# A change to a kernel

A Trainium2 kernel in Tile for eight cores. Each change is traced through the code before it is run; then its result is given, and at the end why.

## The reference

~~~python
import numpy as np
import jax
import jax.numpy as jnp
def _softmax(x, axis=-1):
    return jax.nn.softmax(x, axis=axis)
def _gelu(x):
    return jax.nn.gelu(x, approximate=True)
def _silu(x):
    return jax.nn.silu(x)
def _sigmoid(x):
    return jax.nn.sigmoid(x)
def _layernorm(x, axis=-1, eps=1e-05):
    m = jnp.mean(x, axis=axis, keepdims=True)
    v = jnp.var(x, axis=axis, keepdims=True)
    return (x - m) / jnp.sqrt(v + eps)
def _scatter_add(tgt, idx, src, axis=0):
    return tgt.at[idx].add(src)
def _segment_sum(src, seg, n):
    return jax.ops.segment_sum(src, seg, n)
kernel_name = 'mk_seq_postln_d1_jaxref_r8_d03870'
def setup_float32(seed: int=0):
    np.random.seed(seed)
    _w = jnp.asarray
    def _L0_attn_setup():
        import jax, jax.numpy as jnp
        import numpy as np
        import math
        D_MODEL = 128
        NUM_HEADS = 16
        HEAD = D_MODEL // NUM_HEADS
        EPS = 1e-05
        def _layernorm(x, w, b):
            mean = jnp.mean(x, axis=-1, keepdims=True)
            var = jnp.var(x, axis=-1, keepdims=True)
            return (x - mean) * w / jnp.sqrt(var + EPS) + b
        key = jax.random.key(0)
        ks = jax.random.split(key, 5)
        x = jax.random.normal(ks[0], (2, 256, D_MODEL), dtype=jnp.float32)
        wq = jax.random.uniform(ks[1], (NUM_HEADS, D_MODEL, HEAD), dtype=jnp.float32) * 0.02
        wk = jax.random.uniform(ks[2], (NUM_HEADS, D_MODEL, HEAD), dtype=jnp.float32) * 0.02
        wv = jax.random.uniform(ks[3], (NUM_HEADS, D_MODEL, HEAD), dtype=jnp.float32) * 0.02
        wo = jax.random.uniform(ks[4], (D_MODEL, D_MODEL), dtype=jnp.float32) * 0.02
        ln_w = jnp.ones((D_MODEL,), dtype=jnp.float32)
        ln_b = jnp.zeros((D_MODEL,), dtype=jnp.float32)
        return {'x': x, 'ln_w': ln_w, 'ln_b': ln_b, 'wq': wq, 'wk': wk, 'wv': wv, 'wo': wo}
    _L0_attn_in = _L0_attn_setup()
    def _L0_ffn_setup():
        import jax, jax.numpy as jnp
        import numpy as np
        ALPHA = 1.0
        key = jax.random.key(0)
        ks = jax.random.split(key, 7)
        B, S, IN, OUT = (8, 1024, 128, 128)
        RANK, DDIM, UDIM = (4, 100, 50)
        return {'hidden_states': jax.random.normal(ks[0], (B, S, IN), dtype=jnp.float32), 'W': jax.random.normal(ks[1], (OUT, IN), dtype=jnp.float32) * 0.02, 'b': jax.random.normal(ks[2], (OUT,), dtype=jnp.float32) * 0.02, 'lora_down': jax.random.normal(ks[3], (RANK, DDIM), dtype=jnp.float32) * 0.1, 'lora_up': jax.random.normal(ks[4], (UDIM, RANK), dtype=jnp.float32) * 0.1, 'down_aux': jax.random.normal(ks[5], (DDIM, IN), dtype=jnp.float32) * 0.03, 'up_aux': jax.random.normal(ks[6], (OUT, UDIM), dtype=jnp.float32) * 0.03}
    _L0_ffn_in = _L0_ffn_setup()
    _d = {'L0_attn_x': _L0_attn_in['x'], 'L0_attn_ln_w': _L0_attn_in['ln_w'], 'L0_attn_ln_b': _L0_attn_in['ln_b'], 'L0_attn_wq': _L0_attn_in['wq'], 'L0_attn_wk': _L0_attn_in['wk'], 'L0_attn_wv': _L0_attn_in['wv'], 'L0_attn_wo': _L0_attn_in['wo'], 'L0_ffn_W': _L0_ffn_in['W'], 'L0_ffn_b': _L0_ffn_in['b'], 'L0_ffn_lora_down': _L0_ffn_in['lora_down'], 'L0_ffn_lora_up': _L0_ffn_in['lora_up'], 'L0_ffn_down_aux': _L0_ffn_in['down_aux'], 'L0_ffn_up_aux': _L0_ffn_in['up_aux']}
    _x0 = _d['L0_attn_x']
    _d['L0_attn_x'] = jax.random.normal(jax.random.fold_in(jax.random.key(0), 1), (32, 256, 128), dtype=_x0.dtype)
    del _x0
    return _d
def reference_float32(L0_attn_x, L0_attn_ln_w, L0_attn_ln_b, L0_attn_wq, L0_attn_wk, L0_attn_wv, L0_attn_wo, L0_ffn_W, L0_ffn_b, L0_ffn_lora_down, L0_ffn_lora_up, L0_ffn_down_aux, L0_ffn_up_aux):
    def _L0_attn_ref(x, ln_w, ln_b, wq, wk, wv, wo):
        import jax, jax.numpy as jnp
        import numpy as np
        import math
        D_MODEL = 128
        NUM_HEADS = 16
        HEAD = D_MODEL // NUM_HEADS
        EPS = 1e-05
        def _layernorm(x, w, b):
            mean = jnp.mean(x, axis=-1, keepdims=True)
            var = jnp.var(x, axis=-1, keepdims=True)
            return (x - mean) * w / jnp.sqrt(var + EPS) + b
        y = _layernorm(x, ln_w, ln_b)
        seq_len = y.shape[-2]
        q = jnp.einsum('bsd,hde->bhse', y, wq)
        k = jnp.einsum('bsd,hde->bhse', y, wk)
        v = jnp.einsum('bsd,hde->bhse', y, wv)
        scores = jnp.einsum('bhse,bhte->bhst', q, k) / math.sqrt(HEAD)
        causal = jnp.triu(jnp.full((seq_len, seq_len), -jnp.inf, dtype=scores.dtype), k=1)
        scores = scores + causal
        weights = jax.nn.softmax(scores, axis=-1)
        attn = jnp.einsum('bhst,bhte->bshe', weights, v)
        attn = attn.reshape(*attn.shape[:-2], -1)
        out = attn @ wo
        return out + x
    def _L0_ffn_ref(hidden_states, W, b, lora_down, lora_up, down_aux, up_aux):
        import jax, jax.numpy as jnp
        import numpy as np
        ALPHA = 1.0
        lilora_weight = up_aux @ (lora_up @ (lora_down @ down_aux))
        base = jnp.einsum('bsi,oi->bso', hidden_states, W) + b
        delta = jnp.einsum('bsi,oi->bso', hidden_states, lilora_weight)
        return base + ALPHA * delta
    x = L0_attn_x
    x = _layernorm(x + _L0_attn_ref(x, L0_attn_ln_w, L0_attn_ln_b, L0_attn_wq, L0_attn_wk, L0_attn_wv, L0_attn_wo), axis=-1)
    x = _layernorm(x + _L0_ffn_ref(x, L0_ffn_W, L0_ffn_b, L0_ffn_lora_down, L0_ffn_lora_up, L0_ffn_down_aux, L0_ffn_up_aux), axis=-1)
    return x
_drawn_inputs = setup_float32
def setup_float32(seed=0):
    import zlib
    import numpy as np
    out = dict(_drawn_inputs(seed))
    spreads = {'L0_attn_ln_w': (1.0, 0.6), 'L0_attn_ln_b': (0.0, 0.8)}
    factors = {'L0_attn_wq': 8.0,
     'L0_attn_wk': 8.0,
     'L0_attn_wv': 8.0,
     'L0_attn_wo': 8.0,
     'L0_ffn_b': 8.553,
     'L0_ffn_lora_down': 3.965,
     'L0_ffn_lora_up': 4.372,
     'L0_ffn_down_aux': 3.672,
     'L0_ffn_up_aux': 4.074}
    for name, (base, spread) in spreads.items():
        noise = np.random.default_rng([zlib.crc32(name.encode()), seed]).standard_normal(out[name].shape)
        drawn = base * np.exp(spread * noise) if base else spread * noise
        out[name] = jnp.asarray(drawn.astype(out[name].dtype))
    for name, factor in factors.items():
        out[name] = (out[name] * factor).astype(out[name].dtype)
    return out
def setup_inputs():
    return {k: jnp.asarray(v).astype(jnp.bfloat16) for k, v in setup_float32(0).items()}
def reference(**inputs):
    out = reference_float32(**{k: v.astype(jnp.float32) for k, v in inputs.items()})
    return jax.tree.map(lambda v: v.astype(jnp.bfloat16), out)
~~~

## The kernel

This version passes the check below.

~~~python
import concourse.bass as bass
import concourse.tile as tile
from concourse import mybir
from concourse.libnrt import PhysicalAddress, logical_to_physical_core_id
from concourse.replica_groups import get_dma_mask_from_physical
F32 = mybir.dt.float32
BF16 = mybir.dt.bfloat16
AF = mybir.ActivationFunctionType
ALU = mybir.AluOpType
ENG = mybir.EngineType
P = 128
NB = 4
S = 256
D = 128
H = 16
E = 8
EPS = 1e-5
PAIRS = (False, True, True, False)
GROUPS = [list(range(8))]
REC_MIN, REC_MAX = 1e-33, 1e20
def input_shard_spec():
    return {}
def _route(arm):
    rank = arm.logical % 8
    root = logical_to_physical_core_id(arm.logical - rank, arm.node_id_4)
    pa = PhysicalAddress.from_phys(root, node_id=arm.node_id_4)
    mask = None if rank == 0 else get_dma_mask_from_physical(int(arm) % 128, root)
    return rank, pa, mask
ORDER = """
ident kz1 va2 ident2 cmat warm0 va0 hmj kz0 va1 warm1 va3 hm warm3 kz2 warm4 warm8 kz3 x0 a00st warm2 a01st r00ln
warm6 r00ex lnw lnwf wq wqs qzz2 xh00 r01ln warm7 r01ex xh01 warm5 wk wks lnb lnbf tpx01 qzz3 x1 a1st tpx00 warm9
warm10 xT00 r1ln xT01 wv r1ex mq00 mk00 warm11 nm1 q00 x2 k0v0_0 warm12 xh1 k0v2_0 z0 mq01 mv00 k0v1_0 x3 mk01 mv01
k0v3_0 warm13 q01 k0v2_1 wo z1 sc000 k0v3_1 k0v1_1 vaug00 a2st k0v0_1 warm14 pt000 tpx1 sc001 xT1 a3st mq1 pt001 mk1
pm000 sc010 k1 ffw vaug01@DVE r2ln kv1_1 q1 sc011 r2ex bbc pt010 nm2 nm3 pm001 kv0_1 xh2@DVE mv1 ff0 av000 vaug1
kv2_1 pt011 tpx2 sc012 ff1 pm010 kv3_1 z1h1 ff2 av001 xT2 pt012 xh3 sc013 ff3 z1h0 mq2 av010 pm011 pt013 q2 sc100
woc pm012 z1_2 mk2 ff4 pt100 sc101 z2_2 pm013 ff5 av012 z3_2 k2 pt101 av011 pm100 sc110 kv0_2 tpx3 av013 kv1_2 pt110
xT3 sc111 pm101 onw0 z0_2 mq3 mk3 pt111 mv2 sc112 kv2_2 q3 pm110 k3 tpw0 kv3_2 av100 pt112 oTw0 sc113 pm111 vaug2
kv2_3 zw0 pt113 av101 kv1_3 pm112 bw0st sc200 kv0_3 av111 zbw0 pt200 av110 pm113 z0_3 sc210 z2_3 av112 rbw0ln pt210
av113 pm200 sc201 z1_3 onw1 tp2w0 z3_3 rbw0ex pt201 sc211 zTw0 pm210 kv3_3 tpw1 mv3 uw0 pt211 oTw1 sc212 pm201 yw0
zw1 cw0st pt212 av200 sc213 pm211 vaug3 av210 rcw0ln bw1st pt213 av201 pm212 sc300 zbw1 av211 rcw0ex rbw1ln av212
pm213 pt300 yow0 tp2w1 sc310 zTw1 sndw0 av213 rbw1ex pt310 uw1 pm300 sc301 onw2 yw1 pt301 tpw2 pm310 sc311 oTw2
cw1st zw2 storew0 pt311 pm301 sc312 zbw2 av300 bw2st pt312 tp2w2 sc313 pm311 zTw2 av301 rbw2ln uw2 rcw1ln pm312 onw3
rbw2ex pt313 yw2 tpw3 av312 av310 oTw3 rcw1ex cw2st pm313 zw3 yow1@ACT av311 zbw3 rcw2ln av313 bw3st sndw1 rcw2ex
tp2w3 zTw3@ACT onw4 rbw3ln uw3 rbw3ex yow2@ACT tpw4 yw3 oTw4 cw3st zw4 sndw2 zbw4 rcw3ln bw4st rcw3ex tp2w4 storew1
zTw4@ACT yow3 rbw4ln flag1 uw4 rbw4ex sndw3 flag0 yw4 sndf cw4st storew2 rcw4ln rcw4ex yow4 sndw4 storew3 storew4
"""
class Plan:
    def __init__(self, pools):
        self.ops, self.writer, self.pools = [], {}, pools
    def op(self, name, eng, dur, fn, reads=(), writes=(), b=0, use=(), alloc=None, at=0, extra=0, bank=None, alt=None):
        o = dict(name=name, i=len(self.ops), eng=eng, dur=dur, fn=fn, b=b, at=at, extra=extra, alloc=alloc,
                 use=list(use) + ([alloc[1]] if alloc else []), reads=list(reads), writes=list(writes) + [name])
        o["bank"] = o["use"] if bank is None else [bank]
        o["alt"] = alt
        self.ops.append(o)
    def emit(self):
        by = {o["name"]: o for o in self.ops}
        for n in ORDER.split():
            n, _, other = n.partition("@")
            (by[n]["alt"][2] if other else by[n]["fn"])()
def exact(tc, nc, x_d, out, cp, scp, opp, msp, c):
    V, A, G, PE_ = nc.vector, nc.scalar, nc.gpsimd, nc.tensor
    AX = mybir.AxisListType.X
    def ct(shape, name, dt=BF16):
        return cp.tile(shape, dt, name="e_" + name)
    def ms(shape=(P, 512), dt=F32):
        return msp.tile(list(shape), dt, name="ms")
    def stats(src, mv, rs, st):
        for t in range(2):
            V.bn_stats(out=st[:, t, :], in_=src[:, t, :])
        for t in range(2):
            V.bn_aggr(out=mv[:, t, :], in_=st[:, t, :])
        V.tensor_scalar(out=rs[:], in0=mv[:, :, 1], scalar1=EPS, scalar2=None, op0=ALU.add)
        A.activation(out=rs[:], in_=rs[:], func=AF.Ln)
        A.activation(out=rs[:], in_=rs[:], func=AF.Exp, scale=-0.5)
    cm = ct([P, 2, S], "cm", F32)
    G.memset(cm[:], 0.0)
    G.affine_select(out=cm[:], in_=cm[:], pattern=[[P, 2], [-1, S]], compare_op=ALU.is_ge, fill=-3.0e38, base=0,
                    channel_multiplier=1)
    x, xh, xT = ct([P, 2, D], "x"), ct([P, 2, D], "xh"), ct([P, S], "xT")
    q, k = ct([P, S], "q"), ct([P, S], "k")
    mv, rs, st = ct([P, 2, 2], "mv", F32), ct([P, 2], "rs", F32), ct([P, 2, 6], "st", F32)
    mv1, rs1 = ct([P, 2, 2], "mv1", F32), ct([P, 2], "rs1", F32)
    sm, pr, pT = ct([P, 4, S], "sm", F32), ct([P, 4, S], "pr"), ct([P, 8, P], "pT")
    mx, rec = ct([P, 4, 1], "mx", F32), ct([P, 4, 1], "rec", F32)
    on, oT = ct([P, 2, H, E], "on"), ct([P, S], "oT")
    zb, zT, y, yo = ct([P, 2, D], "zb"), ct([P, 2, P], "zT"), ct([P, 2, D], "y", F32), ct([P, 2, D], "yo")
    kv, z, vaug = c["kv"], c["z"], c["vaug"]
    NBATCH = x_d.shape[0]
    with tc.For_i(0, NBATCH, 1) as b:
        nc.sync.dma_start(out=x[:], in_=x_d[bass.ds(b, 1)].rearrange("o (t p) d -> p (o t) d", p=P))
        stats(x, mv, rs, st)
        for t in range(2):
            V.tensor_scalar(out=xh[:, t, :], in0=x[:, t, :], scalar1=mv[:, t, 0:1], scalar2=rs[:, t:t + 1],
                            op0=ALU.subtract, op1=ALU.mult)
        tp = ms([P, 2, P], BF16)
        for t in range(2):
            PE_.transpose(tp[:, t, :], xh[:, t, :], c["ident"][:])
        V.tensor_scalar(out=xT[:], in0=tp[:].rearrange("p t s -> p (t s)"), scalar1=c["lnf"][:, 0:1],
                        scalar2=c["lnf"][:, 1:2], op0=ALU.mult, op1=ALU.add)
        qk = ms()
        PE_.matmul(qk[:, 0:S], lhsT=c["wqs"][:], rhs=xT[:], start=True, stop=True)
        PE_.matmul(qk[:, S:2 * S], lhsT=c["wks"][:], rhs=xT[:], start=True, stop=True)
        V.tensor_copy(out=q[:], in_=qk[:, 0:S])
        V.tensor_copy(out=k[:], in_=qk[:, S:2 * S])
        for j in range(4):
            r = slice(32 * j, 32 * j + 32)
            V.tensor_copy(out=kv[r, j, :], in_=k[r, :])
        for t in range(2):
            hs = slice(t * P, t * P + P)
            V.tensor_tensor(out=z[:, :, hs], in0=q[:, hs].unsqueeze(1).broadcast_to((P, 4, P)), in1=c["hm"][:],
                            op=ALU.mult)
        vp = ms()
        for t in range(2):
            PE_.matmul(vp[:, t * P:(t + 1) * P], lhsT=xT[:, t * P:(t + 1) * P], rhs=c["wvs"], start=True, stop=True)
        V.tensor_copy(out=vaug[:, :, :, 0:E], in_=vp[:, 0:S].rearrange("p (t h e) -> p t h e", t=2, h=H))
        for t in range(2):
            with tc.For_i(0, 4, 1) as j:
                sc = scp.tile([P, 2, 512], F32, name="sc")
                s4 = sc[:].rearrange("p a (b t) -> p (a b) t", b=2)
                for g in range(4):
                    PE_.matmul(s4[:, g, :], lhsT=z[:, g, t * P:(t + 1) * P],
                               rhs=kv[:, bass.ds(j, 1), :].rearrange("p o t -> p (o t)"), start=True, stop=True)
                V.tensor_tensor(out=sm[:], in0=s4, in1=cm[:, t:t + 1, :].broadcast_to((P, 4, S)), op=ALU.add)
                V.tensor_reduce(out=mx[:], in_=sm[:], axis=AX, op=ALU.max)
                V.tensor_tensor(out=sm[:], in0=sm[:], in1=mx[:].broadcast_to((P, 4, S)), op=ALU.subtract)
                A.activation(out=pr[:], in_=sm[:], func=AF.Exp)
                pp = ms([P, 8, P], BF16)
                for g in range(4):
                    for u in range(2):
                        PE_.transpose(pp[:, 2 * g + u, :], pr[:, g, u * P:(u + 1) * P], c["ident"][:])
                V.tensor_copy(out=pT[:], in_=pp[:])
                o = opp.tile([P, 4, E + 1], F32, name="o")
                for g in range(4):
                    for u in range(2):
                        PE_.matmul(o[:, g, :], lhsT=pT[:, 2 * g + u, :],
                                   rhs=vaug[:, u, bass.ds(4 * j + g, 1), :].rearrange("p o e -> p (o e)"),
                                   start=u == 0, stop=u == 1)
                V.reciprocal(out=rec[:], in_=o[:, :, E:E + 1])
                V.tensor_tensor(out=on[:, t, bass.ds(4 * j, 4), :], in0=o[:, :, 0:E],
                                in1=rec[:].broadcast_to((P, 4, E)), op=ALU.mult)
        tp = ms([P, 2, P], BF16)
        for t in range(2):
            PE_.transpose(tp[:, t, :], on[:, t, :, :].rearrange("p h e -> p (h e)"), c["ident"][:])
        V.tensor_copy(out=oT[:], in_=tp[:].rearrange("p t s -> p (t s)"))
        zp = ms([P, 2, D])
        for t in range(2):
            PE_.matmul(zp[:, t, :], lhsT=c["ident2"][:], rhs=x[:, t, :], start=True, stop=False)
            PE_.matmul(zp[:, t, :], lhsT=oT[:, t * P:(t + 1) * P], rhs=c["woc"][:], start=False, stop=True)
        V.scalar_tensor_tensor(out=zb[:], in0=mv[:, :, 0:1].broadcast_to((P, 2, D)), scalar=-2.0, in1=zp[:],
                               op0=ALU.mult, op1=ALU.add)
        stats(zp, mv1, rs1, st)
        tp = ms([P, 2, P], BF16)
        for t in range(2):
            PE_.transpose(tp[:, t, :], zb[:, t, :], c["ident"][:])
        V.tensor_copy(out=zT[:], in_=tp[:])
        up = ms([P, 2, D])
        for t in range(2):
            PE_.matmul(up[:, t, :], lhsT=zT[:, t, :], rhs=c["weT"][:], start=True, stop=True)
        for t in range(2):
            V.scalar_tensor_tensor(out=y[:, t, :], in0=up[:, t, :], scalar=rs1[:, t:t + 1], in1=c["bc"][:],
                                   op0=ALU.mult, op1=ALU.add)
        stats(y, mv1, rs1, st)
        V.tensor_tensor(out=yo[:], in0=y[:], in1=rs1[:].unsqueeze(2).broadcast_to((P, 2, D)), op=ALU.mult)
        nc.sync.dma_start(out=out[bass.ds(b, 1)].rearrange("o (t p) d -> p (o t) d", p=P), in_=yo[:])
def kernel(tc, ins, outs):
    nc = tc.nc
    out = outs[0]
    x_d = ins["L0_attn_x"]
    V, A, G, PE_ = nc.vector, nc.scalar, nc.gpsimd, nc.tensor
    with (
        tc.tile_pool(name="const", bufs=1) as cp,
        tc.psum_pool(name="sc", bufs=2) as scp,
        tc.psum_pool(name="op", bufs=1) as opp,
        tc.psum_pool(name="ms", bufs=3) as msp,
    ):
        def ct(shape, name, dt=BF16):
            return cp.tile(shape, dt, name=name)
        xs = ct([P, NB, 2, D], "xs")
        def load_x(*bs):
            for arm in tc.SwitchCoreId([ENG.SP], n=256):
                r0 = (arm.logical % 8) * NB
                for b in bs:
                    nc.sync.dma_start(out=xs[:, b], in_=x_d[r0 + b].rearrange(
                        "(p t) d -> p t d" if PAIRS[b] else "(t p) d -> p t d", t=2))
        def load_w(eng, n, t):
            eng.dma_start(out=t[:], in_=ins["L0_attn_" + n].rearrange("h d e -> d h e"))
        w3 = {n: ct([P, H, E], n) for n in ("wq", "wk", "wv")}
        lnw, lnb = ct([P, 1], "lnw"), ct([P, 1], "lnb")
        wo, W, ua = ct([P, D], "wo"), ct([P, D], "W"), ct([P, 50], "ua")
        da, ldT, luT = ct([100, D], "da"), ct([100, 4], "ldT"), ct([4, 50], "luT")
        bcol = ct([P, 1], "bcol")
        col = lambda a: a.rearrange("(p o) -> p o", o=1)
        with tc.manual_schedule(engines={ENG.SP, ENG.Activation}):
            load_x(0)
            A.preload_act_table_set("natural_log_exp_and_others")
            load_w(A, "wq", w3["wq"])
            nc.sync.dma_start(out=lnw[:], in_=col(ins["L0_attn_ln_w"]))
            load_w(nc.sync, "wk", w3["wk"])
            nc.sync.dma_start(out=lnb[:], in_=col(ins["L0_attn_ln_b"]))
            load_x(1)
            load_w(nc.sync, "wv", w3["wv"])
            load_x(2, 3)
            nc.sync.dma_start(out=wo[:], in_=ins["L0_attn_wo"][:, :])
            nc.sync.dma_start(out=da[:], in_=ins["L0_ffn_down_aux"][:, :])
            nc.sync.dma_start(out=ldT[:], in_=ins["L0_ffn_lora_down"].rearrange("r k -> k r"))
            nc.sync.dma_start(out=luT[:], in_=ins["L0_ffn_lora_up"].rearrange("u r -> r u"))
            nc.sync.dma_start(out=ua[:], in_=ins["L0_ffn_up_aux"][:, :])
            nc.sync.dma_start(out=W[:], in_=ins["L0_ffn_W"][:, :])
            nc.sync.dma_start(out=bcol[:], in_=col(ins["L0_ffn_b"]))
        pl = Plan({"sc": 2, "o": 1, "ms": 3})
        op = pl.op
        T = {}
        def ms(key, shape=(P, 512), dt=F32):
            T[key] = msp.tile(list(shape), dt, name="ms")
            return T[key]
        for n, t in (("x0", 2520), ("wq", 3420), ("lnw", 3400), ("wk", 4400), ("lnb", 4450), ("x1", 4600), ("wv", 5600),
                     ("x2", 6000), ("x3", 6400), ("wo", 6700), ("ffw", 9000)):
            op(n, "X" + n, 0, lambda: None, at=t)
        ones, ident, ident2 = ct([P, P], "ones"), ct([P, P], "ident"), ct([P, P], "ident2")
        hm = ct([P, 4, P], "hm")
        hmi = ct([P, 4, 32], "hmi", F32)
        hmj = ct([P, 4], "hmj", F32)
        qz = [ct([P, 4, S], f"qz{b}") for b in range(NB)]
        kvt = [ct([P, 4, S], f"kv{b}") for b in range(NB)]
        vaug = [ct([P, 2, H, E + 1], f"vaug{b}") for b in range(NB)]
        def c_ident():
            G.memset(ones[:], 1.0)
            G.affine_select(out=ident[:], in_=ones[:], pattern=[[1, P]], compare_op=ALU.is_equal,
                            fill=0.0, base=0, channel_multiplier=-1)
        op("ident", "POOL", 400, c_ident)
        op("hmj", "DVE", 200, lambda: V.tensor_reduce(out=hmj[:], in_=ident[:].rearrange("p (a g) -> p g a", g=4),
                                                      axis=mybir.AxisListType.X, op=ALU.add), reads=["ident"])
        op("hm", "DVE", 330, lambda: V.tensor_copy(out=hm[:], in_=hmj[:].unsqueeze(2).broadcast_to((P, 4, P))),
           reads=["hmj"])
        op("ident2", "DVE", 100, lambda: V.tensor_scalar(out=ident2[:], in0=ident[:], scalar1=2.0, scalar2=None,
                                                         op0=ALU.mult), reads=["ident"], b=1)
        for b in range(NB):
            e, eng, d = (V, "DVE", 541) if b < 2 else (G, "POOL", 881)
            op(f"kz{b}", eng, d, lambda b=b, e=e: e.memset(kvt[b][:], 0.0), b=b)
            if b > 1:
                op(f"qzz{b}", "POOL", 881, lambda b=b: G.memset(qz[b][:], 0.0), b=b)
            op(f"va{b}", "POOL", 300, lambda b=b: G.memset(vaug[b][:], 1.0), b=b)
        def warm(i):
            if i == 0:
                T["warm"] = opp.tile([P, 512], F32, name="o")
            PE_.matmul(T["warm"][:], lhsT=kvt[1][:, 0, 0:P], rhs=kvt[1][:, 0:2, :], start=True, stop=True)
        for i in range(15):
            op(f"warm{i}", "PE", 427 if i < 9 else 220, lambda i=i: warm(i), alloc=("o", "warm") if i == 0 else None,
               reads=["kz1"] if i == 0 else ["warm0"], use=["warm"], at=0 if i < 9 else 4700 + 450 * (i - 9))
        def rstd(nm, rs, reads, writes, b):
            op(nm + "ln", "ACT", 95, lambda: A.activation(out=rs, in_=rs, func=AF.Ln), reads=reads, b=b)
            op(nm + "ex", "ACT", 95, lambda: A.activation(out=rs, in_=rs, func=AF.Exp, scale=-0.5), reads=[nm + "ln"],
               writes=writes, b=b)
        def stats(nm, n, src, mv, rs, reads, use, b):
            st = ct([P, n, 6], f"st{nm}", F32)
            def f():
                for t in range(n):
                    V.bn_stats(out=st[:, t, :], in_=src(t))
                for t in range(n):
                    V.bn_aggr(out=mv[:, t, :], in_=st[:, t, :])
                V.tensor_scalar(out=rs, in0=mv[:, :, 1], scalar1=EPS, scalar2=None, op0=ALU.add)
            op(nm + "st", "DVE", 273 * n + 175, f, reads=reads, use=use, b=b)
        mv0 = ct([P, NB, 2, 2], "mv0", F32)
        rs0 = ct([P, NB, 2], "rs0", F32)
        for t in range(2):
            stats(f"a0{t}", 1, lambda _, t=t: xs[:, 0, t, :], mv0[:, 0, t:t + 1], rs0[:, 0, t:t + 1], ["x0"], (), 0)
            rstd(f"r0{t}", rs0[:, 0, t:t + 1], [f"a0{t}st"], [f"rs00{t}"], 0)
        for b in range(1, NB):
            stats(f"a{b}", 2, lambda t, b=b: xs[:, b, t, :], mv0[:, b], rs0[:, b], [f"x{b}"], (), b)
        for lo, hi in ((1, 2), (2, 4)):
            rstd(f"r{lo}", rs0[:, lo:hi], [f"a{b}st" for b in range(lo, hi)], [f"rs0{b}" for b in range(lo, hi)], lo)
        perm = lambda w: w.rearrange("d (j g) e -> d j e g", g=4)
        view = lambda t: t[:].rearrange("d (j e g) -> d j e g", j=4, g=4)
        wqs, wks, wvs = ct([P, P], "wqs"), ct([P, P], "wks"), w3["wv"][:].rearrange("p h e -> p (h e)")
        sc8 = 1.0 / (8.0 ** 0.5)
        lnf = ct([P, 2], "lnf", F32)
        op("lnwf", "POOL", 100, lambda: G.tensor_copy(out=lnf[:, 0:1], in_=lnw[:]), reads=["lnw"])
        op("lnbf", "POOL", 100, lambda: G.tensor_copy(out=lnf[:, 1:2], in_=lnb[:]), reads=["lnb"])
        op("wqs", "ACT", 200, lambda: A.mul(out=view(wqs), in_=perm(w3["wq"][:]), mul=sc8), reads=["wq"],
           alt=("DVE", 196, lambda: V.tensor_scalar(out=view(wqs), in0=perm(w3["wq"][:]), scalar1=sc8, scalar2=None,
                                                    op0=ALU.mult)))
        op("wks", "ACT", 200, lambda: A.copy(out=view(wks), in_=perm(w3["wk"][:])), reads=["wk"],
           alt=("DVE", 196, lambda: V.tensor_copy(out=view(wks), in_=perm(w3["wk"][:]))))
        cst, cmv = ct([P, 6], "cst", F32), ct([P, 2], "cmv", F32)
        woc, weT, bc = ct([P, D], "woc"), ct([P, D], "weT"), ct([P, D], "bc", F32)
        cmat, bbc = ct([P, P], "cmat"), ct([P, P], "bbc")
        op("cmat", "DVE", 100, lambda: V.tensor_scalar(out=cmat[:], in0=ident[:], scalar1=-1.0 / D, scalar2=None,
                                                       op0=ALU.add), reads=["ident"], b=1)
        op("bbc", "POOL", 250, lambda: G.tensor_copy(out=bbc[:], in_=bcol[:].broadcast_to((P, P))), reads=["ffw"], b=1)
        def f_woc():
            V.bn_stats(out=cst[:], in_=wo[:])
            V.bn_aggr(out=cmv[:], in_=cst[:])
            V.tensor_scalar(out=woc[:], in0=wo[:], scalar1=cmv[:, 0:1], scalar2=None, op0=ALU.subtract)
        op("woc", "DVE", 540, f_woc, reads=["wo"], b=1)
        a_sb, b_sb, uaT = ct([4, D], "a_sb"), ct([50, D], "b_sb"), ct([50, D], "uaT")
        def ff(i, e=None):
            cp = A.copy if e == "ACT" else V.tensor_copy
            if i == 0:
                ps = ms("ff")
                PE_.matmul(ps[0:4, 0:128], lhsT=ldT[:], rhs=da[:], start=True, stop=True)
                PE_.matmul(ps[0:50, 256:384], lhsT=ua[:], rhs=cmat[:], start=True, stop=True)
                return
            ps = T["ff"]
            if i == 1:
                cp(out=a_sb[:], in_=ps[0:4, 0:128])
                cp(out=uaT[:], in_=ps[0:50, 256:384])
            if i == 2:
                PE_.matmul(ps[0:50, 128:256], lhsT=luT[:], rhs=a_sb[:], start=True, stop=True)
            if i == 3:
                cp(out=b_sb[:], in_=ps[0:50, 128:256])
            if i == 4:
                PE_.matmul(ps[:, 384:512], lhsT=b_sb[:], rhs=uaT[:], start=True, stop=False)
                PE_.matmul(ps[:, 384:512], lhsT=W[:], rhs=cmat[:], start=False, stop=False)
                PE_.matmul(ps[:, 384:512], lhsT=ident[:], rhs=cmat[:], start=False, stop=True)
                PE_.matmul(ps[:, 0:128], lhsT=bbc[:], rhs=cmat[:], start=True, stop=True)
            if i == 5:
                cp(out=weT[:], in_=ps[:, 384:512])
                cp(out=bc[:], in_=ps[:, 0:128])
        for i, (e, d) in enumerate((("PE", 210), ("DVE", 400), ("PE", 110), ("DVE", 200), ("PE", 300), ("DVE", 400))):
            op(f"ff{i}", e, d, lambda i=i: ff(i), b=1,
               reads=["ffw", "ident", "cmat"] if i == 0 else [f"ff{i - 1}"] + ["bbc"] * (i == 4),
               alloc=("ms", "ff") if i == 0 else None, use=["ff"],
               alt=("ACT", d * 0.8, lambda i=i: ff(i, "ACT")) if e == "DVE" else None)
        def front0():
            xh, xT, q = ct([P, 2, D], "xh0"), ct([P, S], "xT0"), ct([P, S], "q0")
            kv, z = kvt[0], qz[0]
            for t in range(2):
                K = lambda n, t=t: f"{n}0{t}"
                ts = slice(t * P, t * P + P)
                op(K("xh"), "DVE", 223, lambda t=t: V.tensor_scalar(
                    out=xh[:, t, :], in0=xs[:, 0, t, :], scalar1=mv0[:, 0, t, 0:1], scalar2=rs0[:, 0, t:t + 1],
                    op0=ALU.subtract, op1=ALU.mult), reads=[K("rs0")])
                op(K("tpx"), "PE", 66, lambda t=t, K=K: PE_.transpose(ms(K("tpx"), [P, P], BF16)[:], xh[:, t, :], ident[:]),
                   reads=[K("xh"), "ident"], alloc=("ms", K("tpx")))
                op(K("xT"), "DVE", 255, lambda ts=ts, K=K: V.tensor_scalar(
                    out=xT[:, ts], in0=T[K("tpx")][:], scalar1=lnf[:, 0:1], scalar2=lnf[:, 1:2], op0=ALU.mult, op1=ALU.add),
                   reads=[K("tpx"), "lnwf", "lnbf"], use=[K("tpx")])
                def mq(ts=ts, K=K):
                    T[K("qk")] = scp.tile([P, 2, 512], F32, name="sc")
                    PE_.matmul(T[K("qk")][:, 0, 0:P], lhsT=wqs[:], rhs=xT[:, ts], start=True, stop=True)
                op(K("mq"), "PE", 66, mq, reads=[K("xT"), "wqs"], alloc=("sc", K("qk")), bank=K("bkq"))
                op(K("mk"), "PE", 66, lambda ts=ts, K=K: PE_.matmul(T[K("qk")][:, 1, 0:P], lhsT=wks[:], rhs=xT[:, ts],
                                                                  start=True, stop=True),
                   reads=[K("xT"), "wks", K("mq")], use=[K("qk")], bank=K("bkk"))
                op(K("mv"), "PE", 66, lambda ts=ts, K=K: PE_.matmul(ms(K("vp"))[:, 0:P], lhsT=xT[:, ts], rhs=wvs,
                                                                  start=True, stop=True),
                   reads=[K("xT"), "wv"], alloc=("ms", K("vp")))
                op(K("vaug"), "ACT", 158, lambda t=t, K=K: A.copy(
                    out=vaug[0][:, t, :, 0:E], in_=T[K("vp")][:, 0:P].rearrange("p (h e) -> p h e", h=H)),
                   reads=[K("mv"), "va0"], use=[K("vp")],
                   alt=("DVE", 198, lambda t=t, K=K: V.tensor_copy(
                       out=vaug[0][:, t, :, 0:E], in_=T[K("vp")][:, 0:P].rearrange("p (h e) -> p h e", h=H))))
                for j in range(4):
                    r = slice(32 * j, 32 * j + 32)
                    op(f"k0v{j}_{t}", "ACT", 158, lambda j=j, r=r, ts=ts, K=K: A.copy(out=kv[r, j, ts],
                                                                                  in_=T[K("qk")][r, 1, 0:P]),
                       reads=[K("mk"), "kz0"], use=[K("qk")], bank=K("bkk"))
                op(K("q"), "DVE", 198, lambda ts=ts, K=K: V.tensor_copy(out=q[:, ts], in_=T[K("qk")][:, 0, 0:P]),
                   reads=[K("mq")], use=[K("qk")], bank=K("bkq"))
                op(f"z{t}", "DVE", 335, lambda ts=ts: V.tensor_tensor(
                    out=z[:, :, ts], in0=q[:, ts].unsqueeze(1).broadcast_to((P, 4, P)), in1=hm[:], op=ALU.mult),
                   reads=[K("q"), "hm"])
        def front(b):
            xh, xT = ct([P, 2, D], f"xh{b}"), ct([P, S], f"xT{b}")
            q, k, kv, z = ct([P, S], f"q{b}"), ct([P, S], f"k{b}"), kvt[b], qz[b]
            nm = ct([P, 2], f"nm{b}", F32)
            K = lambda n: f"{n}{b}"
            xTv = xT[:].rearrange("f (p t) -> f t p", t=2) if PAIRS[b] else xT[:].rearrange("f (t p) -> f t p", t=2)
            def xhat():
                for t in range(2):
                    G.tensor_scalar(out=xh[:, t, :], in0=xs[:, b, t, :], scalar1=rs0[:, b, t:t + 1],
                                    scalar2=nm[:, t:t + 1], op0=ALU.mult, op1=ALU.add)
            op(K("nm"), "DVE", 75, lambda: V.scalar_tensor_tensor(
                out=nm[:], in0=mv0[:, b, :, 0], scalar=-1.0, in1=rs0[:, b], op0=ALU.mult, op1=ALU.mult),
               reads=[K("rs0")], b=b)
            def xhat_v():
                for t in range(2):
                    V.tensor_scalar(out=xh[:, t, :], in0=xs[:, b, t, :], scalar1=rs0[:, b, t:t + 1],
                                    scalar2=nm[:, t:t + 1], op0=ALU.mult, op1=ALU.add)
            op(K("xh"), "POOL", 842, xhat, reads=[K("nm")], b=b, alt=("DVE", 446, xhat_v))
            def tr():
                tp = ms(K("tpx"), [P, 2, P], BF16)
                for t in range(2):
                    PE_.transpose(tp[:, t, :], xh[:, t, :], ident[:])
            op(K("tpx"), "PE", 131, tr, reads=[K("xh"), "ident"], alloc=("ms", K("tpx")), b=b)
            op(K("xT"), "DVE", 330, lambda: V.tensor_scalar(
                out=xTv, in0=T[K("tpx")][:], scalar1=lnf[:, 0:1], scalar2=lnf[:, 1:2], op0=ALU.mult, op1=ALU.add),
               reads=[K("tpx"), "lnwf", "lnbf"], use=[K("tpx")], b=b)
            def proj(lo, w):
                def f():
                    qk = ms(K("qk")) if lo == 0 else T[K("qk")]
                    PE_.matmul(qk[:, lo:lo + S], lhsT=w[:], rhs=xT[:], start=True, stop=True)
                return f
            def mvv():
                vp = ms(K("vp"))
                for t in range(2):
                    PE_.matmul(vp[:, t * P:(t + 1) * P], lhsT=xT[:, t * P:(t + 1) * P], rhs=wvs,
                               start=True, stop=True)
            op(K("mq"), "PE", 131, proj(0, wqs), reads=[K("xT"), "wqs"], alloc=("ms", K("qk")), b=b)
            op(K("mk"), "PE", 131, proj(S, wks), reads=[K("xT"), "wks", K("mq")], use=[K("qk")], b=b)
            op(K("mv"), "PE", 131, mvv, reads=[K("xT"), "wv"], alloc=("ms", K("vp")), b=b)
            vdst = vaug[b][:, :, :, 0:E]
            vsrc = lambda: T[K("vp")][:, 0:S].rearrange("p (t h e) -> p t h e", t=2, h=H)
            ksrc = lambda: T[K("qk")][:, S:2 * S]
            qsrc = lambda: T[K("qk")][:, 0:S]
            op(K("vaug"), "DVE", 331, lambda: V.tensor_copy(out=vdst, in_=vsrc()), reads=[K("mv"), K("va")],
               use=[K("vp")], b=b, alt=("ACT", 264, lambda: A.copy(out=vdst, in_=vsrc())))
            op(K("k"), "DVE", 331, lambda: V.tensor_copy(out=k[:], in_=ksrc()), reads=[K("mk")], use=[K("qk")], b=b,
               alt=("ACT", 264, lambda: A.copy(out=k[:], in_=ksrc())))
            op(K("q"), "DVE", 331, lambda: V.tensor_copy(out=q[:], in_=qsrc()), reads=[K("mq")], use=[K("qk")], b=b,
               alt=("ACT", 264, lambda: A.copy(out=q[:], in_=qsrc())))
            for j in range(4):
                r = slice(32 * j, 32 * j + 32)
                op(K(f"kv{j}_"), "SP", 560, lambda j=j, r=r: nc.sync.dma_start(out=kv[r, j, :], in_=k[r, :]),
                   reads=[K("k"), K("kz")], extra=1700, b=b)
            if b == 1:
                for h in range(2):
                    hs = slice(h * P, h * P + P)
                    op(f"z1h{h}", "DVE", 335, lambda hs=hs: V.tensor_tensor(
                        out=z[:, :, hs], in0=q[:, hs].unsqueeze(1).broadcast_to((P, 4, P)), in1=hm[:], op=ALU.mult),
                       reads=[K("q"), "hm"], b=b)
            else:
                for g in range(4):
                    op(K(f"z{g}_"), "SP", 560, lambda g=g: nc.sync.dma_start(out=z[g::4, g, :], in_=q[g::4, :]),
                       reads=[K("q"), K("qzz")], extra=1700, b=b)
        def unit(b, h, i):
            U = lambda n: f"{n}{b}{h}{i}"
            pt = ct([P, 2, 4, P], U("pt"))
            def scores():
                sc = T[U("sc")] = scp.tile([P, 2, 512], F32, name="sc")
                for c in range(2):
                    j, t = (2 * i + c, 0) if h == 0 else (i, c)
                    PE_.matmul(sc[:, c, :], lhsT=kvt[b][:, j, t * P:(t + 1) * P],
                               rhs=qz[b][:, :, h * P:(h + 1) * P], start=True, stop=True)
            if b == 0:
                need = [f"z{h}"] + ([f"k0v{2 * i}_0", f"k0v{2 * i + 1}_0"] if h == 0 else [f"k0v{i}_0", f"k0v{i}_1"])
            else:
                need = ([f"z1h{h}"] if b == 1 else [f"z{g}_{b}" for g in range(4)]) + ([f"kv{2 * i}_{b}", f"kv{2 * i + 1}_{b}"] if h == 0 else [f"kv{i}_{b}"])
            op(U("sc"), "PE", 530, scores, reads=need, alloc=("sc", U("sc")), b=b)
            op(U("pt"), "ACT", 904, lambda: A.activation(out=pt[:].rearrange("p c g s -> p c (g s)"), in_=T[U("sc")][:],
                                                         func=AF.Exp), reads=[U("sc")], use=[U("sc")], b=b)
            def mask():
                dg = pt[:] if h == 0 else pt[:, 1]
                G.affine_select(out=dg, in_=dg, pattern=[[0, 2], [0, 4], [1, P]][h:], compare_op=ALU.is_ge,
                                fill=0.0, base=0, channel_multiplier=-1)
            op(U("pm"), "POOL", 579 if h else 1033, mask, reads=[U("pt")], b=b)
            def av():
                o = T[f"o{b}"]
                for g in range(4):
                    for c in range(2):
                        if h == 0:
                            hd = 4 * (2 * i + c) + g
                            PE_.matmul(o[:, 0, hd, :], lhsT=pt[:, c, g, :], rhs=vaug[b][:, 0, hd, :],
                                       start=True, stop=True)
                        else:
                            hd = 4 * i + g
                            PE_.matmul(o[:, 1, hd, :], lhsT=pt[:, c, g, :], rhs=vaug[b][:, c, hd, :],
                                       start=c == 0, stop=c == 1)
            def av0():
                T[f"o{b}"] = opp.tile([P, 2, H, E + 1], F32, name="o")
                av()
            first = h == 0 and i == 0
            op(U("av"), "PE", 225, av0 if first else av, reads=[U("pm")] + ([f"vaug{b}"] if b else ["vaug00", "vaug01"][:h + 1]) + ([] if first else [f"av{b}00"]),
               alloc=("o", f"o{b}") if first else None, use=[f"o{b}"], b=b)
        recs = ct([P, NB, 2, H, 1], "recs", F32)
        flag = ct([P, 2], "flag", F32)
        flags = ct([P, 8, 2], "flags", F32)
        fmm = ct([P, 2], "fmm", F32)
        waves = [(b, (0, 1)) for b in range(NB - 1)] + [(NB - 1, (0,)), (NB - 1, (1,))]
        got = [ct([P, 8, len(ts) * D], f"got{w}") for w, (b, ts) in enumerate(waves)]
        yos = [ct([P, len(ts), D], f"yo{w}") for w, (b, ts) in enumerate(waves)]
        def back(w, cc):
            b, ts = waves[w]
            n, t0 = len(ts), ts[0]
            K = lambda s: f"{s}w{w}"
            rec = recs[:, b, t0:t0 + n]
            on, oT = ct([P, n, H, E], K("on")), ct([P, n * P], K("oT"))
            zb, zT = ct([P, n, D], K("zb")), ct([P, n, P], K("zT"))
            mv, rs = ct([P, n, 2], K("mv"), F32), ct([P, n], K("rs"), F32)
            mv2, rs2 = ct([P, n, 2], K("mv2"), F32), ct([P, n], K("rs2"), F32)
            y, yo = ct([P, n, D], K("y"), F32), yos[w]
            def norm():
                o = T[f"o{b}"]
                V.reciprocal(out=rec, in_=o[:, t0:t0 + n, :, E:E + 1])
                V.tensor_tensor(out=on[:], in0=o[:, t0:t0 + n, :, 0:E], in1=rec.broadcast_to((P, n, H, E)), op=ALU.mult)
            op(K("on"), "DVE", 250 + 200 * n, norm, use=[f"o{b}"], b=b,
               reads=[f"av{b}{t}{i}" for t in ts for i in range(2 + 2 * t)])
            def tr1():
                tp = ms(K("tp"), [P, n, P], BF16)
                for t in range(n):
                    PE_.transpose(tp[:, t, :], on[:, t, :, :].rearrange("p h e -> p (h e)"), ident[:])
            op(K("tp"), "PE", 66 * n, tr1, reads=[K("on")], alloc=("ms", K("tp")), b=b)
            osrc = lambda: T[K("tp")][:].rearrange("p t s -> p (t s)")
            op(K("oT"), "DVE", 66 + 66 * n, lambda: V.tensor_copy(out=oT[:], in_=osrc()), reads=[K("tp")],
               use=[K("tp")], b=b, alt=("ACT", 51 + 107 * n, lambda: A.copy(out=oT[:], in_=osrc())))
            def mm_o():
                z = ms(K("z"), [P, n, P])
                for t in range(n):
                    PE_.matmul(z[:, t, :], lhsT=ident2[:], rhs=xs[:, b, ts[t], :], start=True, stop=False)
                    lt = oT[:].rearrange("f (p t) -> f t p", t=n)[:, t, :] if PAIRS[b] else oT[:, t * P:(t + 1) * P]
                    PE_.matmul(z[:, t, :], lhsT=lt, rhs=woc[:], start=False, stop=True)
            op(K("z"), "PE", 135 * n, mm_o, reads=[K("oT"), "ident2", "woc"], alloc=("ms", K("z")), b=b)
            op(K("zb"), "DVE", 65 + 135 * n, lambda: V.scalar_tensor_tensor(
                out=zb[:], in0=mv0[:, b, t0:t0 + n, 0:1].broadcast_to((P, n, D)), scalar=-2.0, in1=T[K("z")][:],
                op0=ALU.mult, op1=ALU.add), reads=[K("z")], use=[K("z")], b=b)
            stats(K("b"), n, lambda t: T[K("z")][:, t, :], mv, rs[:], [K("z")], [K("z")], b)
            rstd(K("rb"), rs[:], [K("b") + "st"], [K("rsb")], b)
            def tr2():
                tp2 = ms(K("tp2"), [P, n, P], BF16)
                for t in range(n):
                    PE_.transpose(tp2[:, t, :], zb[:, t, :], ident[:])
            op(K("tp2"), "PE", 66 * n, tr2, reads=[K("zb")], alloc=("ms", K("tp2")), b=b)
            op(K("zT"), "DVE", 66 + 66 * n, lambda: V.tensor_copy(out=zT[:], in_=T[K("tp2")][:]),
               reads=[K("tp2")], use=[K("tp2")], b=b,
               alt=("ACT", 51 + 107 * n, lambda: A.copy(out=zT[:], in_=T[K("tp2")][:])))
            def mm_f():
                u = ms(K("u"), [P, n, P])
                for j in range(n):
                    PE_.matmul(u[:, j, :], lhsT=zT[:, j, :], rhs=weT[:], start=True, stop=True)
            op(K("u"), "PE", 66 * n, mm_f, reads=[K("zT"), "ff5"], alloc=("ms", K("u")), b=b)
            def yf():
                for j in range(n):
                    V.scalar_tensor_tensor(out=y[:, j, :], in0=T[K("u")][:, j, :], scalar=rs[:, j:j + 1], in1=bc[:],
                                           op0=ALU.mult, op1=ALU.add)
            op(K("y"), "DVE", 263 * n, yf, reads=[K("u"), K("rsb")], use=[K("u")], b=b)
            stats(K("c"), n, lambda t: y[:, t, :], mv2, rs2[:], [K("y")], (), b)
            rstd(K("rc"), rs2[:], [K("c") + "st"], [K("rsc")], b)
            def fin():
                if n == 1:
                    V.tensor_scalar(out=yo[:, 0, :], in0=y[:, 0, :], scalar1=rs2[:, 0:1], scalar2=None, op0=ALU.mult)
                else:
                    V.tensor_tensor(out=yo[:], in0=y[:], in1=rs2[:].unsqueeze(2).broadcast_to((P, n, D)), op=ALU.mult)
            def fin_a():
                for j in range(n):
                    A.activation(out=yo[:, j, :], in_=y[:, j, :], func=AF.Copy, scale=rs2[:, j:j + 1])
            op(K("yo"), "DVE", 58 + 138 * n, fin, reads=[K("rsc")], b=b, alt=("ACT", 293 * n, fin_a))
            def send():
                for arm in tc.SwitchCoreId([ENG.Pool], n=256):
                    rank, pa, rmask = _route(arm)
                    if rank == 0:
                        cc.wait_entry_barrier(synchronizes=[got[w][:]])
                    else:
                        cc.remote_dma(got[w][:, rank, :], yo[:].rearrange("p j o -> p (j o)"),
                                      remote_sem=cc.sems[w], pid=pa.pnc, routing_id=pa.rid, dma_engine_mask=rmask)
            op(K("snd"), "POOL", 400, send, reads=[K("yo")], b=b, extra=1900)
            op(K("store"), "XDQ", 1456 if PAIRS[b] else 1456 * n, lambda: None, reads=[K("snd")], b=b)
        def f_flag(i):
            V.tensor_reduce(out=flag[:, i:i + 1], in_=recs[:].rearrange("p b t h o -> p (b t h o)"),
                            axis=mybir.AxisListType.X, op=(ALU.max, ALU.min)[i])
        for i in range(2):
            op(f"flag{i}", "DVE", 200, lambda i=i: f_flag(i), reads=[f"onw{w}" for w in range(len(waves))], b=NB - 1)
        def send_flag(cc):
            for arm in tc.SwitchCoreId([ENG.Pool], n=256):
                rank, pa, rmask = _route(arm)
                if rank == 0:
                    cc.wait_entry_barrier(synchronizes=[flags[:]])
                else:
                    cc.remote_dma(flags[:, rank, :], flag[:], remote_sem=cc.sems[len(waves)], pid=pa.pnc,
                                  routing_id=pa.rid, dma_engine_mask=rmask)
        op("sndf", "POOL", 400, lambda: send_flag(cc), reads=["flag0", "flag1"], b=NB - 1)
        nw = len(waves)
        with tc.collective(replica_groups=GROUPS, shared_outs=[g[:] for g in got] + [flags[:]], sems=nw + 1) as cc, \
                tc.manual_schedule(engines={ENG.PE, ENG.DVE, ENG.Activation, ENG.Pool}):
            front0()
            for b in range(1, NB):
                front(b)
            for b in range(NB):
                for h in range(2):
                    for i in range(2 + 2 * h):
                        unit(b, h, i)
            for w in range(nw):
                back(w, cc)
            pl.emit()
            for arm in tc.SwitchCoreId([ENG.Pool, ENG.SP, ENG.DVE], n=256):
                rank, pa, rmask = _route(arm)
                if rank == 0:
                    inc = sum(bin(get_dma_mask_from_physical(
                        logical_to_physical_core_id(arm.logical + r, arm.node_id_4), int(arm) % 128)).count("1")
                        for r in range(1, 8))
                    for w, (b, ts) in enumerate(waves):
                        if PAIRS[b]:
                            ov = out.rearrange("(r b) (p t) o -> b p r (t o)", b=NB, t=2)[b]
                            pieces = [(ov, yos[w][:].rearrange("p t o -> p (t o)"), got[w][:])]
                        else:
                            ov = out.rearrange("(r b) (t p) o -> b t p r o", b=NB, t=2)[b]
                            pieces = [(ov[t], yos[w][:, t - ts[0], :], got[w][:, :, (t - ts[0]) * D:(t - ts[0] + 1) * D])
                                      for t in ts]
                        for o_, mine, _ in pieces:
                            nc.sync.dma_start(out=o_[:, 0, :], in_=mine)
                        cc.wait_inc(cc.sems[w], inc, acquire=[got[w][:]])
                        for o_, _, theirs in pieces:
                            nc.sync.dma_start(out=o_[:, 1:8, :], in_=theirs[:, 1:8, :])
                    cc.wait_inc(cc.sems[nw], inc, acquire=[flags[:]])
                    V.tensor_copy(out=flags[:, 0, :], in_=flag[:])
                    V.tensor_reduce(out=fmm[:, 0:1], in_=flags[:, :, 0], axis=mybir.AxisListType.X, op=ALU.max)
                    V.tensor_reduce(out=fmm[:, 1:2], in_=flags[:, :, 1], axis=mybir.AxisListType.X, op=ALU.min)
                else:
                    V.tensor_copy(out=fmm[:], in_=flag[:])
        okay = ct([P, 2], "okay", F32)
        bad = ct([P, 1], "bad")
        nbad = ct([1, 1], "nbad", mybir.dt.int32)
        V.tensor_scalar(out=okay[:, 0:1], in0=fmm[:, 0:1], scalar1=REC_MAX, scalar2=None, op0=ALU.is_lt)
        V.tensor_scalar(out=okay[:, 1:2], in0=fmm[:, 1:2], scalar1=REC_MIN, scalar2=None, op0=ALU.is_gt)
        V.scalar_tensor_tensor(out=bad[:], in0=okay[:, 0:1], scalar=1.0, in1=okay[:, 1:2], op0=ALU.mult, op1=ALU.mult)
        bps = ms("bad")
        PE_.matmul(bps[0:1, 0:1], lhsT=bad[:], rhs=ones[:, 0:1], start=True, stop=True)
        V.tensor_scalar(out=nbad[:], in0=bps[0:1, 0:1], scalar1=-1.0, scalar2=float(P), op0=ALU.mult, op1=ALU.add)
        unsafe = nc.values_load(nbad[0:1, 0:1], min_val=0, max_val=P)
        with tc.If(unsafe > 0, preferred_fallthrough_block=False):
            exact(tc, nc, x_d, out, cp, scp, opp, msp, dict(
                ident=ident, ident2=ident2, hm=hm, lnf=lnf, wqs=wqs, wks=wks, wvs=wvs, woc=woc, weT=weT, bc=bc,
                kv=kvt[0], z=qz[0], vaug=vaug[0], ones=ones))
~~~

## The check

Each version is built for the chip and then run in the instruction-level simulator with its race detector on. The run must end, and the outputs must be finite and agree with the reference within bounds. A version can fail by a data race, a semaphore race, a deadlock, NaN or inf, wrong values, a read of memory that it has not written, or a refusal by the build. The simulator fills memory that was never written with NaN and refuses most reads of bytes that still belong to an earlier tile. Tile gives a tile its slot at its first write; tiles of one tag take their slots in the order in which the code first writes them, while other ready work may be reordered; a deadlock over slots is found when the kernel is built.

## Change 1, to the kernel above

~~~diff
--- before.py
+++ after.py
@@ -439,7 +439,7 @@
                 need = ([f"z1h{h}"] if b == 1 else [f"z{g}_{b}" for g in range(4)]) + ([f"kv{2 * i}_{b}", f"kv{2 * i + 1}_{b}"] if h == 0 else [f"kv{i}_{b}"])
             op(U("sc"), "PE", 530, scores, reads=need, alloc=("sc", U("sc")), b=b)
             op(U("pt"), "ACT", 904, lambda: A.activation(out=pt[:].rearrange("p c g s -> p c (g s)"), in_=T[U("sc")][:],
-                                                         func=AF.Exp), reads=[U("sc")], use=[U("sc")], b=b)
+                                                         func=AF.Exp, bias=-40.0), reads=[U("sc")], use=[U("sc")], b=b)
             def mask():
                 dg = pt[:] if h == 0 else pt[:, 1]
                 G.affine_select(out=dg, in_=dg, pattern=[[0, 2], [0, 4], [1, P]][h:], compare_op=ALU.is_ge,
~~~

### Trace

1. The diff has one hunk. In `unit`, the op `U("pt")` gains `bias=-40.0` on its Exp activation. It reads the PSUM tile `T[U("sc")]` (tag `sc`, [P, 2, 512] F32, two banks) and writes the SBUF tile `pt` ([P, 2, 4, P] BF16). Shapes, tags, semaphores, `reads=` and `ORDER` stay. The 24 units (b 0..3, six each) all get it; `exact` does not.

2. Is the operand legal? The Trainium skill page on ScalarE says ACTIVATE computes func(scale * in + bias), with scale and bias as immediates or [128,1] pointers. A constant -40.0 is therefore a legal instruction form, and no tile has to be filled first. The passing code nowhere gives a nonzero float bias: `stats` adds EPS on VectorE before the Ln. How the builder carries this constant is not in the printed lines, so it stays a residual risk and not a finding.

3. Does any order change? First unit 0,0,0: `scores` writes both banks of an `sc` tile, the activation reads them, `mask` rewrites `pt`, and `av` reads it. Middle unit 2,0,1 and last unit 3,1,3 have the same accesses. An immediate adds no access to shared data, so slots, waits and bank use remain as they were. `preload_act_table_set("natural_log_exp_and_others")` still covers Exp, since the function did not change.

4. Does the factor cancel? Each element becomes e^-40 * e^s, where e^-40 is about 4.25e-18. `vaug` is memset to 1.0 and only columns `0:E` are overwritten, so column E sums the same shifted weights. For h = 0 one key tile enters; for h = 1 the chain runs `start=c == 0, stop=c == 1`. All heads and both chunks use the same -40. Then `V.reciprocal(out=rec, in_=o[..., E:E + 1])` and the multiply by `rec` remove the factor from numerator and denominator alike.

5. Is precision lost in BF16? BF16 has the exponent range of fp32, so 4e-18 is an ordinary normal number and relative rounding keeps its size. The normal numbers end near s - 40 = -87, which is s = -47. In a row whose largest score is above -6, such a key weighs at most e^-41 of the largest, so nothing visible vanishes. At the upper end overflow moves from s = 88 to about 128, which is farther off.

6. The guard needs numbers. `REC_MAX = 1e20` requires the shifted sum to exceed 1e-20, so the unshifted sum must exceed 1e-20 / 4.25e-18 = 2.35e-3, a log-sum of -6.05. `REC_MIN = 1e-33` requires a shifted sum below 1e33, a log-sum below about 116 where it was 76 before. Can a row fall below -6.05? Every causal row includes its own key, so its sum is at least e^(self score).

7. Size of that self score: `wq` and `wk` are uniform on [0, 0.16), mean 0.08, deviation 0.046. With deviation of y near 1.64 per feature, the zero-mean part of q and k is about 0.046 * 18.6 = 0.86 per element. The common mean adds a nonnegative square. The negative part of q.k/sqrt(8) is roughly 0.13 times a chi-square of eight terms, typically 1. Over 131072 row-heads a value near -4 or -5 is a rare extreme, and a positive part must also vanish there. The guard most likely stays quiet, with modest margin.

8. What happens if it does trip? `flag` takes max and min of `recs`; rank 0 reduces all eight cores' flags into `fmm`, and `bad`, `nbad` and `unsafe` follow. `tc.If(unsafe > 0...)` runs `exact`, which subtracts each row's maximum before its own Exp without the bias and rewrites every batch of `out`. A zero sum would give an infinite reciprocal, but that needs self scores near -47 or below, which step 7 excludes. A trip would cost time, not wrong values.

9. Weighing: no new shared access, no changed wait, a constant that cancels exactly, and a guard still on the safe side with a correct fallback. The riskiest new access is the bias operand itself; the documented immediate form closes it, with the builder's handling as the remaining doubt. For values, the closing line is the multiply by `rec.broadcast_to((P, n, H, E))`. The forecast is that the version should pass.

Verdict before the run: it passes the check (chance of passing: 64 in 100).

### Result

The version passed the check.

## Why change 1 passed

A near version produced NaN or inf:

~~~text
concourse.bass_interp.WorkerFailure: Worker process crashed during simulation: 1 (exit code 1), 2 (exit code 1), 3 (exit code 1), 4 (exit code 1), 5 (exit code 1), 6 (exit code 1), 7 (exit code 1), 8 (exit code 1)
Worker 1 raised bass_rust.NonfiniteError: dt.float32@sc_1398_set:[[1024, 128], [1, 1024]]_acted has 7256 nonfinite elements, 5.535888671875%
(The other workers' errors are in this exception's `raised`, and on stderr.)
~~~

From that version to this one:

~~~diff
--- before.py
+++ after.py
@@ -440,5 +440,5 @@
             op(U("sc"), "PE", 530, scores, reads=need, alloc=("sc", U("sc")), b=b)
             op(U("pt"), "ACT", 904, lambda: A.activation(out=pt[:].rearrange("p c g s -> p c (g s)"), in_=T[U("sc")][:],
-                                                         func=AF.Exp, scale=30.0), reads=[U("sc")], use=[U("sc")], b=b)
+                                                         func=AF.Exp, bias=-40.0), reads=[U("sc")], use=[U("sc")], b=b)
             def mask():
                 dg = pt[:] if h == 0 else pt[:, 1]
~~~

Softmax divides out a shift that is the same for every score, and the code itself settles the case. With `bias=-40.0` each weight becomes e^-40 * e^s. `G.memset(vaug[b][:], 1.0)` leaves column E at one, so column E sums the same shifted weights, and `V.reciprocal(out=rec, ...)` followed by the multiply in `norm` cancels the factor in every head and chunk.

The place most easily broken is the range of the Exp, which subtracts no row maximum and runs before `mask`, so non-causal scores pass through it too. The near version multiplied the scores instead: `scale=30.0` passes the fp32 limit, about e^88.7, once s exceeds about 2.96. Its message names the `sc` tile after activation, with 7256 of 131072 elements nonfinite, which is 5.54%. The present line moves that limit from about 88.7 up to about 128.7.

At the low end, `REC_MAX` trips only when a row's unshifted sum falls below about 2.35e-3. If it did, `exact` subtracts the maximum and carries no bias. Which path ran is not shown.

On a chip. No chip run of this version is shown, and a pass in the simulator leaves that open.

The trace in hindsight. The forecast was right. Step 4 decided it: the common factor cancels through column E and the reciprocal. Steps 5 and 6 give the range limits, and their numbers recount: e^-40 is about 4.25e-18, the guard's edge is a log-sum of -6.05, and the upper one is about 116.

The pass settles the doubt of steps 2 and 9, that the builder accepts the constant bias. Step 7 is a statistical estimate; the result does not show whether the guard stayed quiet, because a run through `exact` could also pass. Step 8's fallback is reasoned from code and not shown to have run.

To carry over. When a constant is put into an unnormalised softmax Exp, check that it is additive and reaches numerator and row sum alike, then recompute the overflow edge and every threshold placed on the reciprocal.
